# A change to a kernel

A Trainium2 kernel in Tile for eight cores. Each change is traced through the code before it is run; then its result is given, and at the end why.

## The inputs

From the reference program:

~~~python
kernel_name = 'mk_conv_attn_hybrid_d2_conv_nchw256_r2_5fb6e2'
~~~

The reference program's inputs, by name, type and shape, before any split over the cores:

~~~text
x: bfloat16 [8, 128, 32, 32]
L0_conv_bn_gamma: bfloat16 [128]
L0_conv_bn_beta: bfloat16 [128]
L0_conv_bn_mean: bfloat16 [128]
L0_conv_bn_var: bfloat16 [128]
L0_conv_dw_w: bfloat16 [128]
L0_conv_pw_w: bfloat16 [384, 128]
L0_conv_out_w: bfloat16 [128, 128]
L0_conv_out_b: bfloat16 [128]
L1_attn_w_qkv: bfloat16 [384, 128]
L1_attn_w_proj: bfloat16 [128, 128]
L1_attn_qn_w: bfloat16 [2]
L1_attn_kn_w: bfloat16 [2]
L1_ffn_Wr: bfloat16 [128, 8]
L1_ffn_br: bfloat16 [8]
L1_ffn_W1: bfloat16 [8, 128, 128]
L1_ffn_b1: bfloat16 [8, 128]
L1_ffn_g1: bfloat16 [8, 128]
L1_ffn_be1: bfloat16 [8, 128]
L1_ffn_m1: bfloat16 [8, 128]
L1_ffn_v1: bfloat16 [8, 128]
L1_ffn_W2: bfloat16 [8, 128, 128]
L1_ffn_b2: bfloat16 [8, 128]
L1_ffn_g2: bfloat16 [8, 128]
L1_ffn_be2: bfloat16 [8, 128]
L1_ffn_m2: bfloat16 [8, 128]
L1_ffn_v2: bfloat16 [8, 128]
L1_ffn_Wo: bfloat16 [8, 128, 128]
L1_ffn_bo: bfloat16 [8, 128]
~~~

## The kernel

This version passes the check below.

~~~python
from contextlib import ExitStack
import ml_dtypes
import numpy as np
from concourse import mybir
F32 = mybir.dt.float32
BF = mybir.dt.bfloat16
ALU = mybir.AluOpType
ACTF = mybir.ActivationFunctionType
AX = mybir.AxisListType
NB = 8
EARLY = 3
LANES = 5
DMAFROM = 2
GROUPS = [list(range(8))]
RING = (3, 2)
MB = 3
SAFE = 60.0
GUARD = 2
def input_shard_spec():
    return {"x": (("core_a", "core_b", "hbm"), None, None, None)}
def _consts():
    p = np.arange(128)
    ident = np.eye(128)
    qmask = ((p[:, None] % 32) // 2 == np.arange(16)[None, :]) * 1.0
    onehot = (p[:, None] // 32 == np.arange(4)[None, :]) * 1.0
    j = np.arange(64)
    m1 = (64 + j[None, :] >= p[:, None]) * 1.0
    m0 = (j[None, :] >= (p[:, None] % 64)) * 1.0
    a = np.concatenate([ident, qmask, onehot, m0, m1], axis=1)
    kt = np.arange(8)
    sel = ((p % 32)[:, None, None] == 4 * kt[None, :, None] + (p // 32)[None, None, :]) * 1.0
    pk = np.where((p >= 32) & (p < 40), p - 32, p)
    sel8 = np.broadcast_to((pk[:, None, None] == kt[None, :, None]), (128, 8, 128)) * 1.0
    return (
        a.astype(ml_dtypes.bfloat16),
        sel.reshape(128, 1024).astype(ml_dtypes.bfloat16),
        sel8.reshape(128, 1024).astype(ml_dtypes.bfloat16),
        sel8[:8].reshape(8, 1024).astype(np.float32),
    )
def kernel(tc, ins, outs):
    nc = tc.nc
    V, S, PE, G = nc.vector, nc.scalar, nc.tensor, nc.gpsimd
    ca, csel, csel8, csel8f = _consts()
    d_ca = nc.inline_tensor(ca, name="k_ca")
    d_sel = nc.inline_tensor(csel, name="k_sel")
    d_sel8 = nc.inline_tensor(csel8, name="k_sel8")
    d_sel8f = nc.inline_tensor(csel8f, name="k_sel8f")
    d_cm = nc.inline_tensor(np.triu(np.full((128, 128), -1e30), 1).astype(ml_dtypes.bfloat16), name="k_cm")
    d_r = [nc.dram_tensor("r_bounce%d" % i, [4, 32, 128], BF) for i in range(NB)]
    x = ins["x"]
    out = outs[0].rearrange("b c h w -> c b (h w)")
    with (
        tc.sbuf_pool(name="const", bufs=1) as cp,
        tc.sbuf_pool(name="work", bufs=2) as wp,
        tc.psum_pool(name="misc", bufs=1) as mp,
        ExitStack() as fast,
    ):
        turn = [0]
        slow = [False]
        e0p = fast.enter_context(tc.sbuf_pool(name="e0", bufs=6))
        ep = fast.enter_context(tc.sbuf_pool(name="eoff", bufs=5))
        sp = fast.enter_context(tc.psum_pool(name="sring", bufs=1))
        op = fast.enter_context(tc.psum_pool(name="opool", bufs=1))
        def scap():
            return RING[turn[0] % len(RING)]
        def sbank():
            n, i = scap(), turn[0] % len(RING)
            turn[0] += 1
            return sp.tile([128, n, 512], F32, tag="S%d" % i, name="S"), n
        lane = ["f"]
        def misc(shape, dt=F32):
            return mp.tile(shape, dt, tag="m" + lane[0], name="m")
        x_sb = cp.tile([128, 1024], BF, name="x_sb")
        bnp = cp.tile([128, 5], BF, name="bnp")
        pw_ld = cp.tile([128, 3, 128], BF, name="pw_ld")
        c_a = cp.tile([128, ca.shape[1]], BF, name="c_a")
        bn = [ins["L0_conv_bn_" + k].rearrange("(p o) -> p o", o=1) for k in ("var", "gamma", "beta", "mean")]
        bn.append(ins["L0_conv_dw_w"].rearrange("(p o) -> p o", o=1))
        S.dma_start(out=x_sb[:], in_=x.rearrange("b c h w -> (b c) (h w)"))
        nc.sync.dma_start(out=bnp[:, 0:1], in_=bn[0])
        G.dma_start(out=bnp[:, 1:2], in_=bn[1])
        nc.sync.dma_start(out=pw_ld[:], in_=ins["L0_conv_pw_w"].rearrange("(a p) c -> p a c", p=128))
        S.dma_start(out=bnp[:, 4:5], in_=bn[4])
        G.dma_start(out=bnp[:, 2:3], in_=bn[2])
        nc.sync.dma_start(out=c_a[:], in_=d_ca[:, :])
        S.dma_start(out=bnp[:, 3:4], in_=bn[3])
        sel = cp.tile([128, 8, 128], BF, name="sel")
        G.dma_start(out=sel[:], in_=d_sel[:, :].rearrange("p (a b) -> p a b", a=8))
        wo_ld = cp.tile([128, 2, 128], BF, name="wo_ld")
        nc.sync.dma_start(out=wo_ld[:, 0, :], in_=ins["L0_conv_out_w"][:, :])
        nc.sync.dma_start(out=wo_ld[:, 1, :], in_=ins["L1_attn_w_proj"][:, :])
        pads = cp.tile([128, 128], BF, name="pads")
        V.memset(pads[:], 0.0)
        nc.sync.dma_start(out=pads[0:1, :], in_=ins["L0_conv_out_b"].rearrange("(o p) -> o p", o=1))
        wq_ld = cp.tile([128, 3, 128], BF, name="wq_ld")
        nc.sync.dma_start(out=wq_ld[:], in_=ins["L1_attn_w_qkv"].rearrange("(a p) c -> p a c", p=128))
        sel8 = cp.tile([128, 8, 128], BF, name="sel8")
        nc.sync.dma_start(out=sel8[:], in_=d_sel8[:, :].rearrange("p (a b) -> p a b", a=8))
        qkw = cp.tile([128, 2, 2], BF, name="qkw")
        for i, k in enumerate(("qn", "kn")):
            nc.sync.dma_start(out=qkw[:, i, :], in_=ins[f"L1_attn_{k}_w"][:].partition_broadcast(128))
        wr = cp.tile([128, 8], BF, name="wr")
        nc.sync.dma_start(out=wr[:], in_=ins["L1_ffn_Wr"][:, :])
        brb = cp.tile([128, 8], BF, name="brb")
        nc.sync.dma_start(out=brb[:], in_=ins["L1_ffn_br"][:].partition_broadcast(128))
        bop = cp.tile([128, 128], BF, name="bop")
        V.memset(bop[:], 0.0)
        nc.sync.dma_start(out=bop[0:8, :], in_=ins["L1_ffn_bo"][:, :])
        sel8f = cp.tile([8, 8, 128], F32, name="sel8f")
        nc.sync.dma_start(out=sel8f[:], in_=d_sel8f[:, :].rearrange("p (a b) -> p a b", a=8))
        p8 = cp.tile([8, 10, 128], BF, name="p8")
        for i, k in enumerate(("v1", "v2", "g1", "g2", "b1", "b2", "m1", "m2", "be1", "be2")):
            nc.sync.dma_start(out=p8[:, i, :], in_=ins["L1_ffn_" + k][:, :])
        wl = []
        for k in ("W1", "W2", "Wo"):
            w = cp.tile([128, 8, 128], BF, name="ld_" + k)
            nc.sync.dma_start(out=w[:], in_=ins["L1_ffn_" + k].rearrange("e d h -> d e h"))
            wl.append(w)
        W1l, W2l, Wo = wl
        ident = c_a[:, 0:128]
        qmask = c_a[:, 128:144]
        onehot = c_a[:, 144:148]
        m0 = c_a[:, 148:212]
        m1 = c_a[:, 212:276]
        Kt = cp.tile([128, 1024], BF, name="Kt")
        V6o = cp.tile([128, 8, 64, 6], BF, name="V6o")
        V6d = [cp.tile([128, 4, 16, 6], BF, name=f"V6d{i}") for i in range(4)]
        T = cp.tile([128, 8, 128], F32, name="T")
        wTp = [cp.tile([128, 128], BF, name=f"wTp{i}") for i in range(2)]
        G.memset(V6o[:], 1.0)
        for i in range(4):
            G.memset(V6d[i][:], 0.0)
            G.memset(V6d[i][0:64, :, 0:8, 2:3], 1.0)
            G.memset(V6d[i][64:128, :, 8:16, 2:3], 1.0)
            G.memset(V6d[i][:, :, :, 5:6], 1.0)
        for i in range(2):
            G.memset(wTp[i][:], 0.0)
        eps5 = cp.tile([128, 1], F32, name="eps5")
        V.memset(eps5[:], 1e-5)
        eps6 = cp.tile([128, 1], F32, name="eps6")
        V.memset(eps6[:], 1e-6)
        eps3 = cp.tile([128, 1], F32, name="eps3")
        V.memset(eps3[:], 1e-3)
        S.preload_act_table_set("natural_log_exp_and_others")
        def rsqrt(out_ap, in_ap, eps, shape, scale=1.0):
            n = in_ap.shape[0]
            tmp = wp.tile(shape, F32, tag="rs%d%s" % (shape[1], lane[0]), name="rs")
            S.activation(tmp[0:n], in_ap, ACTF.Ln, bias=eps[0:n], scale=scale)
            S.activation(out_ap, tmp[0:n], ACTF.Exp, scale=-0.5)
        bnf = cp.tile([128, 8], F32, name="bnf")
        rsqrt(bnf[:, 0:1], bnp[:, 0:1], eps5, [128, 1])
        V.tensor_tensor(bnf[:, 1:2], bnp[:, 1:2], bnp[:, 4:5], ALU.mult)
        V.tensor_tensor(bnf[:, 2:3], bnf[:, 0:1], bnf[:, 1:2], ALU.mult)
        V.tensor_tensor(bnf[:, 3:4], bnp[:, 3:4], bnf[:, 2:3], ALU.mult)
        V.tensor_tensor(bnf[:, 4:5], bnp[:, 2:3], bnp[:, 4:5], ALU.mult)
        V.tensor_tensor(bnf[:, 5:6], bnf[:, 4:5], bnf[:, 3:4], ALU.subtract)
        xn = cp.tile([128, 1024], BF, name="xn")
        V.tensor_scalar(xn[:], x_sb[:], bnf[:, 2:3], bnf[:, 5:6], ALU.mult, ALU.add)
        pwT = cp.tile([128, 4, 3, 32], BF, name="pwT")
        tp = misc([128, 3, 128], BF)
        for a in range(3):
            PE.transpose(tp[:, a, :], pw_ld[:, a, :], ident)
        V.tensor_copy(pwT[:].rearrange("p n k c -> p (n k c)"), tp[:].rearrange("p a c -> p (a c)"))
        Q0 = cp.tile([128, 1024], BF, name="Q0")
        K0 = cp.tile([128, 1024], BF, name="K0")
        V0 = cp.tile([128, 8, 128], BF, name="V0")
        pw3 = cp.tile([128, 3, 128], BF, name="pw3")
        for kind in range(3):
            V.tensor_copy(pw3[:, kind, :].rearrange("p (n c) -> p n c", n=4), pwT[:, :, kind, :])
        for kind, dst in ((1, K0), (0, Q0)):
            ps, _ = sbank()
            for h in range(2):
                PE.matmul(ps[:, h, :], lhsT=pw3[:, kind, :], rhs=xn[:, 512 * h : 512 * h + 512], start=True, stop=True)
            (S.copy if kind == 1 else V.tensor_copy)(dst[:].rearrange("p (a b) -> p a b", a=2), ps[:, 0:2, :])
        ps, _ = sbank()
        for t in range(8):
            PE.matmul(ps[:, t // 4, 128 * (t % 4) : 128 * (t % 4) + 128], lhsT=xn[:, 128 * t : 128 * t + 128], rhs=pw3[:, 2, :], start=True, stop=True)
        S.copy(V0[:].rearrange("p (a b) c -> p a (b c)", a=2), ps[:, 0:2, :])
        wqkvT = cp.tile([128, 384], BF, name="wqkvT")
        woT = cp.tile([128, 2, 128], BF, name="woT")
        def late_weights():
            tp = misc([128, 2, 128], BF)
            for a in range(2):
                PE.transpose(tp[:, a, :], wo_ld[:, a, :], ident)
            S.copy(woT[:], tp[:])
            tp = misc([128, 3, 128], BF)
            for a in range(3):
                PE.transpose(tp[:, a, :], wq_ld[:, a, :], ident)
            S.copy(wqkvT[:], tp[:].rearrange("p a c -> p (a c)"))
        prod = cp.tile([128, 2], F32, name="qkprod")
        qmw = cp.tile([128, 16], F32, name="qmw")
        zero = cp.tile([128, 384], BF, name="zero")
        V.memset(zero[:], 0.0)
        def make_qmw():
            V.tensor_tensor(prod[:], qkw[:, 0, :], qkw[:, 1, :], ALU.mult)
            par = cp.tile([128, 2], F32, name="par")
            V.tensor_reduce(par[:], ident.rearrange("p (a d) -> p d a", d=2), AX.X, ALU.add)
            V.tensor_tensor(par[:], par[:], prod[:], ALU.mult)
            col = cp.tile([128, 1], F32, name="qcol")
            V.tensor_reduce(col[:], par[:], AX.X, ALU.add)
            V.tensor_scalar(qmw[:], qmask, col[:], float(1.0 / np.sqrt(2.0)), ALU.mult, ALU.mult)
            G.tensor_copy(qmx[:], qmw[:, :, None].to_broadcast([128, 16, 128]))
        qmx = cp.tile([128, 16, 128], BF, name="qmx")
        shc = cp.tile([128, 2, 8], F32, name="shc")
        def fold_ffn():
            sc = cp.tile([8, 2, 128], F32, name="ffsc")
            sh = cp.tile([8, 2, 128], BF, name="ffsh")
            tmp = cp.tile([8, 2, 128], F32, name="fftmp")
            rsqrt(sc[:].rearrange("p a b -> p (a b)"), p8[:, 0:2, :].rearrange("p a b -> p (a b)"), eps3, [8, 256])
            V.tensor_tensor(sc[:], sc[:], p8[:, 2:4, :], ALU.mult)
            V.tensor_tensor(tmp[:], p8[:, 4:6, :], p8[:, 6:8, :], ALU.subtract)
            V.tensor_tensor(tmp[:], tmp[:], sc[:], ALU.mult)
            V.tensor_tensor(tmp[:], tmp[:], p8[:, 8:10, :], ALU.add)
            yield
            for l, (Wl, Ws) in enumerate(((W1l, W1l), (W2l, W2l))):
                for hf in range(2):
                    yield
                    ps = misc([128, 4, 128])
                    for e in range(4):
                        PE.matmul(ps[:, e, :], lhsT=sel8f[:, 4 * hf + e, :], rhs=sc[:, l, :], start=True, stop=True)
                    V.tensor_tensor(Ws[:, 4 * hf : 4 * hf + 4, :], Wl[:, 4 * hf : 4 * hf + 4, :], ps[:], ALU.mult)
            ps = misc([128, 2, 8])
            for l in range(2):
                PE.matmul(ps[:, l, :], lhsT=tmp[:, l, :], rhs=sel8f[:, :, 0], start=True, stop=True)
            V.tensor_copy(shc[:], ps[:])
        INV = float(1.0 / np.sqrt(32.0))
        units0 = [(n, h) for h in range(2) for n in range(4)]
        E0s = {}
        def cpy(b):
            return S.copy if b < EARLY else V.tensor_copy
        def qk0(b, lo, cnt):
            q = slice(128 * b, 128 * b + 128)
            ps, _ = sbank()
            us = units0[lo : lo + cnt]
            for i in range(4):
                for u, (n, h) in enumerate(us):
                    r = slice(32 * n, 32 * n + 32)
                    kt = 4 * h + i
                    PE.matmul(ps[:, u, 128 * i : 128 * i + 128], lhsT=K0[r, 128 * kt : 128 * kt + 128], rhs=Q0[r, q], start=True, stop=True)
            return ps
        def exp0(b, lo, cnt, ps):
            if lo == 0:
                E0s[b] = e0p.tile([128, 8, 512], BF, tag="E0", name="E0")
            S.activation(E0s[b][:, lo : lo + cnt, :], ps[:, 0:cnt, :], ACTF.Exp, scale=INV)
        def L0(b, both):
            E0 = E0s[b]
            D = misc([128, 128])
            for u, (n, h) in enumerate(units0):
                for i in range(4):
                    kt = 4 * h + i
                    PE.matmul(D[:, 32 * n + 4 * kt : 32 * n + 4 * kt + 4], lhsT=E0[:, u, 128 * i : 128 * i + 128], rhs=onehot, start=True, stop=True)
            yield
            R = wp.tile([128, 128], BF, tag="R", name="R")
            with nc.allow_low_precision(reason="softmax weights are bf16"):
                V.reciprocal(R[:], D[:])
            yield
            tp = misc([128, 128], BF)
            PE.transpose(tp[:], R[:], ident)
            RT = wp.tile([128, 128], BF, tag="RT", name="RT")
            cpy(b)(RT[:], tp[:])
            yield
            if b < DMAFROM or slow[0]:
                for u, (n, h) in enumerate(units0):
                    if both:
                        lane[0] = "fm"[u % 2]
                    ps = misc([128, 512])
                    r = slice(32 * n, 32 * n + 32)
                    for i in range(4):
                        PE.matmul(ps[:, 128 * i : 128 * i + 128], lhsT=sel[r, 4 * h + i, :], rhs=RT[r, :], start=True, stop=True)
                    V.tensor_tensor(E0[:, u, :], E0[:, u, :], ps[:], ALU.mult)
                    if not both or u % 2:
                        yield
            else:
                nc.sync.dma_start(out=d_r[b].rearrange("y k q -> k y q"), in_=RT[:])
                RB = e0p.tile([128, 4, 8, 128], BF, tag="RB", name="RB", bufs=1)
                for yy in range(4):
                    nc.sync.dma_start(
                        out=RB[32 * yy : 32 * yy + 32].rearrange("p n k q -> p (n k q)"),
                        in_=d_r[b][yy].rearrange("k q -> (k q)").partition_broadcast(32),
                    )
                yield 0 if b == 2 else 8
                for h in range(2):
                    E4 = E0[:, 4 * h : 4 * h + 4, :].rearrange("p n (i q) -> p n i q", i=4)
                    V.tensor_tensor(E4, E4, RB[:, :, 4 * h : 4 * h + 4, :], ALU.mult)
                yield
            O = misc([128, 4, 32])
            for n in range(4):
                for kt in range(8):
                    PE.matmul(
                        O[:, n, :], lhsT=E0[:, 4 * (kt // 4) + n, 128 * (kt % 4) : 128 * (kt % 4) + 128], rhs=V0[:, kt, 32 * n : 32 * n + 32],
                        start=(kt == 0), stop=(kt == 7),
                    )
            Os = wp.tile([128, 128], BF, tag="Os", name="Os")
            cpy(b)(Os[:], O[:].rearrange("p n c -> p (n c)"))
            yield
            tp = misc([128, 128], BF)
            PE.transpose(tp[:], Os[:], ident)
            OTs = wp.tile([128, 128], BF, tag="OTs", name="OTs")
            cpy(b)(OTs[:], tp[:])
            yield
            return OTs
        def layernorm(src, dst, tag):
            st = wp.tile([128, 6], F32, tag="st" + tag, name="st")
            mv = wp.tile([128, 2], F32, tag="mv" + tag, name="mv")
            V.bn_stats(st[:], src)
            V.bn_aggr(mv[:], st[:])
            rstd = wp.tile([128, 1], F32, tag="rstd" + tag, name="rstd")
            rsqrt(rstd[:], mv[:, 1:2], eps5, [128, 1])
            if dst is not None:
                V.tensor_copy(dst, src)
                src = dst
            y = wp.tile([128, 128], BF, tag=tag, name="lny")
            V.tensor_scalar(y[:], src, mv[:, 0:1], rstd[:], ALU.subtract, ALU.mult)
            yield
            tp = misc([128, 128], BF)
            PE.transpose(tp[:], y[:], ident)
            yT = wp.tile([128, 128], BF, tag=tag + "T", name="lnyT")
            V.tensor_copy(yT[:], tp[:])
            yield
            return yT
        Qms, sts = {}, {}
        def prep(b, OTs):
            q = slice(128 * b, 128 * b + 128)
            t = misc([128, 128])
            PE.matmul(t[:], lhsT=x_sb[:, q], rhs=ident, start=True, stop=False)
            PE.matmul(t[:], lhsT=sel8[:, 0, :], rhs=pads[:], start=False, stop=False)
            PE.matmul(t[:], lhsT=OTs[:], rhs=woT[:, 0, :], start=False, stop=True)
            yT = yield from layernorm(t[:], T[:, b, :], "ln1")
            qkv = misc([128, 512])
            PE.matmul(qkv[:, 0:384], lhsT=yT[:], rhs=wqkvT[:], start=True, stop=True)
            ydup = wp.tile([128, 2, 64], BF, tag="ydup", name="ydup")
            G.tensor_copy(ydup[:], yT[:, None, 0:64].to_broadcast([128, 2, 64]))
            PE.matmul(qkv[:, 384:512], lhsT=ydup[:].rearrange("p a b -> p (a b)"), rhs=wqkvT[:, 256:384], start=True, stop=True)
            yield
            qk3 = qkv[:, 0:256].rearrange("p (h d) -> p h d", d=2)
            sq = wp.tile([128, 128, 2], F32, tag="sq", name="sq")
            qks = wp.tile([128, 256], F32, tag="qks", name="qks")
            V.tensor_copy(qks[:], qkv[:, 0:256])
            qk3 = qks[:].rearrange("p (h d) -> p h d", d=2)
            vv = wp.tile([128, 2, 128], BF, tag="vv", name="vv")
            cpy(b)(vv[:], qkv[:, 256:512].rearrange("p (a b) -> p a b", a=2))
            V.tensor_tensor(sq[:], qk3, qk3, ALU.mult)
            ss = wp.tile([128, 128], F32, tag="ss", name="ss")
            V.tensor_tensor(ss[:], sq[:, :, 0], sq[:, :, 1], ALU.add)
            rr = wp.tile([128, 128], F32, tag="rr", name="rr")
            rsqrt(rr[:], ss[:], eps6, [128, 128], scale=0.5)
            yield
            v4 = vv[:, 0, :].rearrange("p (h d) -> p h d", d=2)
            vd = V6d[b % 4]
            v5 = vv[:, 0, :].rearrange("p (g s d) -> p g s d", g=4, d=2)
            v6 = vv[:, 1, :].rearrange("p (g s d) -> p g s d", g=4, d=2)
            G.tensor_copy(vd[0:64, :, 0:8, 0:2], v5[0:64, :, 0:8, :])
            G.tensor_copy(vd[64:128, :, 8:16, 0:2], v6[64:128, :, 8:16, :])
            G.tensor_copy(vd[:].rearrange("p g s c -> p (g s) c")[:, :, 3:5], v4)
            G.tensor_copy(V6o[:, b, :, 0:2], v4)
            G.tensor_copy(V6o[:, b, :, 3:5], v4)
            qkn = wp.tile([128, 256], BF, tag="qkn", name="qkn")
            V.tensor_tensor(
                qkn[:].rearrange("p (h d) -> p h d", d=2), qk3, rr[:, :, None].to_broadcast([128, 128, 2]), ALU.mult
            )
            yield
            tp = misc([128, 2, 128], BF)
            PE.transpose(tp[:, 0, :], qkn[:, 0:128], ident)
            PE.transpose(tp[:, 1, :], qkn[:, 128:256], ident)
            qT = wp.tile([128, 128], BF, tag="qT", name="qT")
            V.tensor_copy(qT[:], tp[:, 0, :])
            cpy(b)(Kt[:, q], tp[:, 1, :])
            Qm = wp.tile([128, 16, 128], BF, tag="Qm", name="Qm", bufs=4)
            V.tensor_tensor(Qm[:], qT[:, None, :].to_broadcast([128, 16, 128]), qmx[:], ALU.mult)
            Qms[b] = Qm
            yield
        def front(b, both=False):
            OTs = yield from L0(b, both)
            yield from prep(b, OTs)
        ctx = {}
        def groups():
            for b in range(NB):
                a0, a1 = list(range(4)), list(range(8))
                off = [(kt, j, g) for kt in range(b) for j in range(4) for g in range(4)]
                seq = []
                cap = yield ("begin", b, None)
                while b == 1 and off:
                    us, off = off[:cap], off[cap:]
                    cap = yield ("off", b, us)
                while a0 or a1:
                    if cap == 2 and a0 or not a1:
                        us, a0 = a0[:2], a0[2:]
                        kind = "a0"
                    else:
                        us, a1 = a1[:cap], a1[cap:]
                        kind = "a1"
                    cap = yield (kind, b, us)
                while off:
                    us, off = off[:cap], off[cap:]
                    cap = yield ("off", b, us)
        def qk(kind, b, us):
            kd = 128 * b
            Qm = Qms[b]
            ps, _ = sbank()
            for i, u in enumerate(us):
                if kind == "a0":
                    r = slice(32 * u, 32 * u + 32)
                    for half in range(2):
                        PE.matmul(
                            ps[64 * half : 64 * half + 64, i, :], lhsT=Kt[r, kd : kd + 64],
                            rhs=Qm[r, 8 * half : 8 * half + 8, 0:64], start=True, stop=True,
                            tile_position=(32 * u, 64 * half), skip_group_check=True,
                        )
                elif kind == "a1":
                    g, jj = u % 4, u // 4
                    r = slice(32 * g, 32 * g + 32)
                    PE.matmul(ps[:, i, :], lhsT=Kt[r, kd : kd + 128], rhs=Qm[r, 8 * jj : 8 * jj + 8, 64:128], start=True, stop=True)
                else:
                    kt, j, g = u
                    r = slice(32 * g, 32 * g + 32)
                    PE.matmul(ps[:, i, :], lhsT=Kt[r, 128 * kt : 128 * kt + 128], rhs=Qm[r, 4 * j : 4 * j + 4, :], start=True, stop=True)
            return ps
        def begin(b):
            ctx[b] = [None, None, 0]
        def exps(kind, b, us, ps):
            n = len(us)
            if kind != "off" and ctx[b][1] is None:
                ctx[b][1] = wp.tile([128, 2, 4, 8, 128], BF, tag="Ed", name="Ed", bufs=1)
            Ed = ctx[b][1]
            if kind == "a0":
                Ea = wp.tile([128, 2, 512], BF, tag="Ea", name="Ea")
                S.activation(Ea[:, 0:n, :], ps[:, 0:n, :], ACTF.Exp)
                with tc.high_priority(offset=2000):
                    for jj in range(2):
                        V.tensor_tensor(
                            Ed[:, jj, us[0] : us[0] + n, :, 0:64].rearrange("p g s q -> p (g s) q"),
                            Ea[:, 0:n, :].rearrange("p g (s q) -> p (g s) q", q=64),
                            m0[:, None, :].to_broadcast([128, 8 * n, 64]), ALU.mult,
                        )
                return None
            if kind == "a1":
                eu = Ed[:].rearrange("p j g s q -> p (j g) s q")
                dst = eu[:, us[0] : us[0] + n, :, 64:128].rearrange("p u s q -> p (u s) q")
                S.activation(dst, ps[:, 0:n, :].rearrange("p u (s q) -> p (u s) q", q=64), ACTF.Exp)
                with tc.high_priority(offset=2000):
                    V.tensor_tensor(dst, dst, m1[:, None, :].to_broadcast([128, 8 * n, 64]), ALU.mult)
                return None
            E = ep.tile([128, 3, 512], BF, tag="E", name="E")
            S.activation(E[:, 0:n, :], ps[:, 0:n, :], ACTF.Exp)
            return E
        def zero_o(b):
            o = op.tile([128, 64, 6], F32, tag="o", name="o")
            PE.matmul(o[:].rearrange("p h c -> p (h c)"), lhsT=zero[:, 0:128], rhs=zero[:], start=True, stop=False, skip_group_check=True)
            ctx[b][0] = o
        def pvs(kind, b, us, E):
            o, Ed, _ = ctx[b]
            if kind != "off":
                ctx[b][2] += len(us)
                if ctx[b][2] == 12:
                    for s in range(16):
                        for g in range(4):
                            h = 16 * g + s
                            PE.matmul(o[:, h, :], lhsT=Ed[:, s // 8, g, s % 8, :], rhs=V6d[b % 4][:, g, s, :], start=False, stop=False, skip_group_check=True)
                return
            for i, (kt, j, g) in enumerate(us):
                for k in range(4):
                    h = 16 * g + 4 * j + k
                    PE.matmul(o[:, h, :], lhsT=E[:, i, 128 * k : 128 * k + 128], rhs=V6o[:, kt, h, :], start=False, stop=False, skip_group_check=True)
        def evac(b):
            o = ctx[b][0]
            osb = wp.tile([128, 64, 3], F32, tag="osb", name="osb", bufs=4)
            V.tensor_copy(osb[0:64], o[0:64, :, 0:3])
            (S.copy if b == NB - 1 else V.tensor_copy)(osb[64:128], o[64:128, :, 3:6])
            return osb
        def last_experts(lT, lga):
            h = [[wp.tile([128, 4, 128], BF, tag="lh%d%d" % (l, i), name="lh", bufs=1) for i in range(2)] for l in range(2)]
            def layer(l):
                for i in range(2):
                    ps, _ = sbank()
                    for e in range(4):
                        ee = 4 * i + e
                        PE.matmul(
                            ps[:, 0, 128 * e : 128 * e + 128], lhsT=(W2l if l else W1l)[:, ee, :],
                            rhs=(h[0][i][:, e, :] if l else lT[:]), start=True, stop=True,
                        )
                    yield ps
            def act(l, i, ps):
                for e in range(4):
                    ee = 4 * i + e
                    z = ps[:, 0, 128 * e : 128 * e + 128]
                    if i == 0:
                        V.tensor_scalar(h[l][i][:, e, :], z, shc[:, l, ee : ee + 1], 0.0, ALU.add, ALU.max)
                    else:
                        S.activation(h[l][i][:, e, :], z, ACTF.Relu, bias=shc[:, l, ee : ee + 1])
            p1 = list(layer(0))
            act(0, 0, p1[0])
            act(0, 1, p1[1])
            gs = wp.tile([128, 8], F32, tag="gs", name="gs")
            V.tensor_reduce(gs[:], lga[:].rearrange("p r e -> p e r"), AX.X, ALU.add)
            V.scalar_tensor_tensor(gs[:], gs[:], 0.125, brb[:], ALU.mult, ALU.add)
            gm = wp.tile([128, 4], F32, tag="gm", name="gm")
            V.tensor_reduce(gm[:, 0:1], gs[:], AX.X, ALU.max, negate=True)
            ge = wp.tile([128, 8], F32, tag="ge", name="ge")
            S.activation(ge[:], gs[:], ACTF.Exp, bias=gm[:, 0:1])
            p2 = list(layer(1))
            V.tensor_reduce(gm[:, 1:2], ge[:], AX.X, ALU.add)
            V.reciprocal(gm[:, 2:3], gm[:, 1:2])
            gw = wp.tile([128, 8], BF, tag="gw", name="gw")
            V.tensor_scalar(gw[:], ge[:], gm[:, 2:3], None, ALU.mult)
            lane[0] = "f"
            tp = misc([128, 128], BF)
            PE.transpose(tp[0:8, :], gw[:], ident)
            wT = wTp[(NB - 1) % 2]
            V.tensor_copy(wT[0:8, :], tp[0:8, :])
            act(1, 0, p2[0])
            act(1, 1, p2[1])
            for i in range(2):
                lane[0] = "mf"[i]
                pw = misc([128, 4, 128])
                for e in range(4):
                    PE.matmul(pw[:, e, :], lhsT=sel8[:, 4 * i + e, :], rhs=wT[:], start=True, stop=True)
                V.tensor_tensor(h[1][i][:], h[1][i][:], pw[:], ALU.mult)
            return wT, h[1]
        def mid(b, osb):
            rc = wp.tile([128, 64], F32, tag="rc", name="rc")
            V.reciprocal(rc[:], osb[:, :, 2])
            y = wp.tile([128, 64, 2], BF, tag="y", name="y")
            V.tensor_tensor(y[:], osb[:, :, 0:2], rc[:, :, None].to_broadcast([128, 64, 2]), ALU.mult)
            yield
            tp = misc([128, 128], BF)
            PE.transpose(tp[:], y[:].rearrange("p h d -> p (h d)"), ident)
            yT = wp.tile([128, 128], BF, tag="yT", name="yT")
            V.tensor_copy(yT[:], tp[:])
            pr = misc([128, 128])
            PE.matmul(pr[:], lhsT=yT[:], rhs=woT[:, 1, :], start=True, stop=True)
            V.tensor_tensor(T[:, b, :], T[:, b, :], pr[:], ALU.add)
            yield
            t2b = wp.tile([128, 128], BF, tag="t2b", name="t2b", bufs=3)
            G.tensor_copy(t2b[:], T[:, b, :])
            lT = yield from layernorm(T[:, b, :], None, "ln2")
            lg = misc([128, 8])
            PE.matmul(lg[:], lhsT=lT[:], rhs=wr[:], start=True, stop=True)
            carry = b == GUARD and not slow[0]
            ne = 9 if carry else 8
            lgs = wp.tile([128, ne], F32, tag="lgs%d" % ne, name="lgs", bufs=1 if carry else 2)
            V.tensor_copy(lgs[:, 0:8], lg[:])
            if carry:
                V.tensor_copy(lgs[:, 8:9], okc[:, 4:5])
            lga = wp.tile([128, 8, ne], F32, tag="lga%d" % ne, name="lga", bufs=1 if carry else 2)
            with tc.collective(replica_groups=GROUPS, shared_outs=[lga[:]], sems=1, stream="lg") as cc:
                inc = cc.remote_dma_broadcast_einops(lga[:], lgs[:], remote_sem=cc.sems[0], repeat="R p f -> S p R f")
                cc.wait_inc(cc.sems[0], inc, acquire=[lga[:]])
            yield
            if b == NB - 1 and not slow[0]:
                with tc.manual_schedule(engines={mybir.EngineType.PE, mybir.EngineType.DVE, mybir.EngineType.Activation}):
                    wT, h2 = last_experts(lT, lga)
            else:
                h1 = wp.tile([128, 8, 128], BF, tag="h1", name="h1", bufs=1)
                h2 = wp.tile([128, 8, 128], BF, tag="h2", name="h2", bufs=1)
                for l, (Ws, src, dst) in enumerate(((W1l, None, h1), (W2l, h1, h2))):
                    for hf in range(2):
                        ps = misc([128, 4, 128])
                        for e in range(4):
                            ee = 4 * hf + e
                            PE.matmul(ps[:, e, :], lhsT=Ws[:, ee, :], rhs=(lT[:] if src is None else src[:, ee, :]), start=True, stop=True)
                        for e in range(4):
                            ee = 4 * hf + e
                            V.tensor_scalar(dst[:, ee, :], ps[:, e, :], shc[:, l, ee : ee + 1], 0.0, ALU.add, ALU.max)
                        yield
                gs = wp.tile([128, 8], F32, tag="gs", name="gs")
                V.tensor_reduce(gs[:], lga[:, :, 0:8].rearrange("p r e -> p e r"), AX.X, ALU.add)
                if carry:
                    okm = cp.tile([128, 2], F32, name="okm")
                    V.tensor_reduce(okm[:, 0:1], lga[:, :, 8], AX.X, ALU.min)
                    V.tensor_scalar(okm[:, 1:2], okm[:, 0:1], -1.0, 1.0, ALU.mult, ALU.add)
                    V.tensor_copy(badi[:], okm[:, 1:2])
                V.scalar_tensor_tensor(gs[:], gs[:], 0.125, brb[:], ALU.mult, ALU.add)
                gm = wp.tile([128, 4], F32, tag="gm", name="gm")
                V.tensor_reduce(gm[:, 0:1], gs[:], AX.X, ALU.max, negate=True)
                ge = wp.tile([128, 8], F32, tag="ge", name="ge")
                S.activation(ge[:], gs[:], ACTF.Exp, bias=gm[:, 0:1])
                yield
                V.tensor_reduce(gm[:, 1:2], ge[:], AX.X, ALU.add)
                V.reciprocal(gm[:, 2:3], gm[:, 1:2])
                gw = wp.tile([128, 8], BF, tag="gw", name="gw")
                V.tensor_scalar(gw[:], ge[:], gm[:, 2:3], None, ALU.mult)
                tp = misc([128, 128], BF)
                PE.transpose(tp[0:8, :], gw[:], ident)
                wT = wTp[b % 2]
                V.tensor_copy(wT[0:8, :], tp[0:8, :])
                yield
                for hf in range(2):
                    ps = misc([128, 4, 128])
                    for e in range(4):
                        PE.matmul(ps[:, e, :], lhsT=sel8[:, 4 * hf + e, :], rhs=wT[:], start=True, stop=True)
                    V.tensor_tensor(h2[:, 4 * hf : 4 * hf + 4, :], h2[:, 4 * hf : 4 * hf + 4, :], ps[:], ALU.mult)
                    yield
            ps = misc([128, 128])
            PE.matmul(ps[:], lhsT=t2b[:], rhs=ident, start=True, stop=False)
            PE.matmul(ps[:], lhsT=bop[:], rhs=wT[:], start=False, stop=False)
            for e in range(8):
                PE.matmul(ps[:], lhsT=Wo[:, e, :], rhs=(h2[e // 4][:, e % 4, :] if b == NB - 1 and not slow[0] else h2[:, e, :]), start=False, stop=(e == 7))
            fin = wp.tile([128, 128], BF, tag="fin", name="fin")
            V.tensor_copy(fin[:], ps[:])
            fa = wp.tile([128, 8, 128], BF, tag="fa", name="fa")
            with tc.collective(replica_groups=GROUPS, shared_outs=[fa[:]], sems=1, stream="fin") as cc:
                inc = cc.remote_dma_broadcast_einops(fa[:], fin[:], remote_sem=cc.sems[0], repeat="R p f -> S p R f")
                cc.wait_inc(cc.sems[0], inc, acquire=[fa[:]])
            nc.sync.dma_start(out=out[:, :, 128 * b : 128 * b + 128], in_=fa[:])
            yield
        okc = cp.tile([128, 8], F32, name="okc")
        badi = cp.tile([128, 1], mybir.dt.int32, name="badi")
        def bounds():
            am = wp.tile([128, 3], F32, tag="am", name="am", bufs=1)
            V.tensor_reduce(am[:, 0:1], Q0[:], AX.X, ALU.max, apply_absolute_value=True)
            yield
            V.tensor_reduce(am[:, 1:2], K0[:], AX.X, ALU.max, apply_absolute_value=True)
            V.tensor_tensor(am[:, 2:3], am[:, 0:1], am[:, 1:2], ALU.mult)
            av = wp.tile([128, 128], BF, tag="av", name="av", bufs=1)
            V.tensor_copy(av[:], am[:, 2:3].to_broadcast([128, 128]))
            ps = misc([128, 4])
            PE.matmul(ps[:], lhsT=av[:], rhs=onehot, start=True, stop=True)
            V.tensor_scalar(okc[:, 0:4], ps[:], INV, SAFE, ALU.mult, ALU.is_le)
            V.tensor_reduce(okc[:, 7:8], prod[:], AX.X, ALU.max, apply_absolute_value=True)
            V.tensor_scalar(okc[:, 5:6], okc[:, 7:8], float(np.sqrt(2.0)), SAFE, ALU.mult, ALU.is_le)
            V.tensor_reduce(okc[:, 6:7], okc[:, 0:4], AX.X, ALU.min)
            V.tensor_tensor(okc[:, 4:5], okc[:, 6:7], okc[:, 5:6], ALU.min)
            yield
        def safe_path(zp, zs, zo):
            cm = zp.tile([128, 128], BF, tag="cm", name="cm", bufs=1)
            nc.sync.dma_start(out=cm[:], in_=d_cm[:, :])
            def scores0(b):
                q = slice(128 * b, 128 * b + 128)
                mx = zp.tile([128, 4, 2, 16], BF, tag="mx", name="mx")
                for lo in range(0, 8, 3):
                    ps = zs.tile([128, 3, 512], F32, tag="zs", name="zs")
                    for i, (n, h) in enumerate(units0[lo : lo + 3]):
                        r = slice(32 * n, 32 * n + 32)
                        PE.matmul(ps[:, i, :], lhsT=Q0[r, q], rhs=K0[r, 512 * h : 512 * h + 512], start=True, stop=True)
                    for i, (n, h) in enumerate(units0[lo : lo + 3]):
                        V.tensor_reduce(mx[:, n, h, :], ps[:, i, :].rearrange("p (y x) -> p y x", x=32), AX.X, ALU.max)
                tp = misc([128, 128], BF)
                PE.transpose(tp[:], mx[:].rearrange("p n h y -> p (n h y)"), ident)
                mT = zp.tile([128, 128], BF, tag="mT", name="mT")
                V.tensor_scalar(mT[:], tp[:], -1.0, None, ALU.mult)
                E0s[b] = E0 = zp.tile([128, 8, 512], BF, tag="zE0", name="zE0")
                for lo in range(0, 8, 3):
                    ps = zs.tile([128, 3, 512], F32, tag="zs", name="zs")
                    us = units0[lo : lo + 3]
                    for i in range(4):
                        for u, (n, h) in enumerate(us):
                            r = slice(32 * n, 32 * n + 32)
                            kt = 4 * h + i
                            o = ps[:, u, 128 * i : 128 * i + 128]
                            PE.matmul(o, lhsT=K0[r, 128 * kt : 128 * kt + 128], rhs=Q0[r, q], start=True, stop=False, skip_group_check=True)
                            PE.matmul(o, lhsT=sel[r, kt, :], rhs=mT[r, :], start=False, stop=True, skip_group_check=True)
                    S.activation(E0[:, lo : lo + len(us), :], ps[:, 0 : len(us), :], ACTF.Exp, scale=INV)
            def attend(b):
                nk = 128 * b + 128
                Qm = Qms[b]
                o = zo.tile([128, 64, 3], F32, tag="zo", name="zo")
                for h in range(64):
                    g, j = h // 16, h % 16
                    r = slice(32 * g, 32 * g + 32)
                    ps = zs.tile([128, 3, 512], F32, tag="zs", name="zs")
                    sc = ps[:].rearrange("p a k -> p (a k)")
                    for c in range(0, nk, 512):
                        e = min(nk, c + 512)
                        PE.matmul(sc[:, c:e], lhsT=Qm[r, j, :], rhs=Kt[r, c:e], start=True, stop=True)
                    V.tensor_tensor(sc[:, nk - 128 : nk], sc[:, nk - 128 : nk], cm[:], ALU.add)
                    nm = zp.tile([128, 1], F32, tag="nm", name="nm")
                    V.tensor_reduce(nm[:], sc[:, 0:nk], AX.X, ALU.max, negate=True)
                    P = zp.tile([128, 1024], BF, tag="zP", name="zP")
                    S.activation(P[:, 0:nk], sc[:, 0:nk], ACTF.Exp, bias=nm[:])
                    tp = zo.tile([128, 8, 128], BF, tag="zt", name="zt")
                    for kt in range(b + 1):
                        PE.transpose(tp[:, kt, :], P[:, 128 * kt : 128 * kt + 128], ident)
                    PT = zp.tile([128, 8, 128], BF, tag="zPT", name="zPT")
                    V.tensor_copy(PT[:, 0 : b + 1, :], tp[:, 0 : b + 1, :])
                    for kt in range(b + 1):
                        PE.matmul(o[:, h, :], lhsT=PT[:, kt, :], rhs=V6o[:, kt, h, 0:3], start=(kt == 0), stop=(kt == b))
                osb = wp.tile([128, 64, 3], F32, tag="osb", name="osb", bufs=4)
                V.tensor_copy(osb[:], o[:])
                return osb
            for b in range(NB):
                lane[0] = "f"
                scores0(b)
                for _ in front(b, False):
                    pass
                osb = attend(b)
                lane[0] = "m"
                for _ in mid(b, osb):
                    pass
        gi = [0]
        fq = {}
        mq = []
        cur = [0]
        def adv(it):
            it[1] = max(1, it[1] - 1)
            try:
                next(it[0])
                return True
            except StopIteration:
                return False
        def adv_f(b):
            lane[0] = "fm"[b % 2] if b < LANES else "f"
            it = fq[b]
            it[1] = max(1, it[1] - 1)
            try:
                it[2] = gi[0] + (next(it[0]) or 0)
            except StopIteration:
                del fq[b]
        def run_f(b):
            while b in fq:
                adv_f(b)
        def step_m():
            lane[0] = "m"
            if mq and not adv(mq[0]):
                mq.pop(0)
            return bool(mq)
        def run_m():
            while step_m():
                pass
        def step_f():
            for b in sorted(fq)[: 2 if min(fq, default=NB) < 4 else 1]:
                if gi[0] >= fq[b][2]:
                    adv_f(b)
        FS, MS = 14, 16
        mq.append([fold_ffn(), 6, "fold"])
        mq.append([bounds(), 2, "bounds"])
        l0q = [b for b in range(NB)]
        def l0_exps(b):
            lo = 0
            while lo < 8:
                cnt = min(scap(), 8 - lo)
                with tc.high_priority(offset=4000):
                    ps = qk0(b, lo, cnt)
                exp0(b, lo, cnt, ps)
                lo += cnt
            fq[b] = [front(b, b == 0), FS, 0]
            l0q.remove(b)
        l0_exps(0)
        late_weights()
        l0_exps(1)
        make_qmw()
        for b in (0, 1, 0, 1, 0, 1, 0, 0, 0, 0):
            adv_f(b)
        while 0 in fq or 1 in fq:
            for b in (0, 1):
                if b in fq:
                    adv_f(b)
        for b in range(2, 6):
            l0_exps(b)
            if b == 2:
                for _ in range(4):
                    adv_f(2)
        stream = groups()
        pend = []
        hist = []
        total = {b: 5 + (16 * b * 2 + 4) // 5 for b in range(NB)}
        left = [sum(total.values())]
        started, over = [False], [False]
        l0_wait, gap = [], [0]
        def fill():
            while not over[0] and len(pend) < 2:
                if l0_wait and gap[0] >= 1:
                    gap[0] = 0
                    b, lo = l0_wait[0]
                    cnt = min(scap(), 8 - lo)
                    with tc.high_priority(offset=4000):
                        ps = qk0(b, lo, cnt)
                    pend.append(("L0", b, (lo, cnt), ps))
                    l0_wait[0][1] += cnt
                    if l0_wait[0][1] >= 8:
                        l0_wait.pop(0)
                    continue
                gap[0] += 1
                try:
                    kind, b, us = stream.send(scap()) if started[0] else next(stream)
                    started[0] = True
                    if kind == "begin":
                        run_f(b)
                        begin(b)
                        if b + 6 < NB:
                            l0_wait.append([b + 6, 0])
                        continue
                except StopIteration:
                    over[0] = True
                    break
                with tc.high_priority(offset=4000):
                    ps = qk(kind, b, us)
                pend.append((kind, b, us, ps))
        def flush(hist):
            for k2, b2, us2, E2 in hist:
                if ctx[b2][0] is None:
                    if b2 > 0:
                        finish(b2 - 1)
                    zero_o(b2)
                pvs(k2, b2, us2, E2)
        def finish(b):
            with tc.high_priority(offset=4000):
                osb = evac(b)
            mq.append([mid(b, osb), MS, "m%d" % b])
        fill()
        seen = -1
        bad = []
        while pend:
            kind, b, us, ps = pend.pop(0)
            if kind == "L0":
                exp0(b, us[0], us[1], ps)
                if us[0] + us[1] == 8:
                    fq[b] = [front(b, b == 0), FS, 0]
                fill()
                continue
            if b != seen:
                seen, bleft = b, total[b]
                if b == NB - 1:
                    while any(it[2] == "m%d" % GUARD for it in mq):
                        step_m()
                    bad.append(nc.values_load(badi[0:1, 0:1], min_val=0, max_val=1))
            cur[0] = b
            E = exps(kind, b, us, ps)
            fill()
            flush(hist)
            hist = [(kind, b, us, E)]
            urgent = sum(it[1] for k, it in fq.items() if k <= b + 2)
            todo = sum(it[1] for it in mq) + MS * max(0, 6 - b)
            n = -(-urgent * 4 // (3 * max(1, bleft)))
            if b <= 2:
                n = max(n, 4)
            m = max(1, -(-todo // max(1, left[0] - 4)))
            bleft -= 1
            gi[0] += 1
            left[0] -= 1
            for _ in range(n):
                step_f()
            for _ in range(m if b >= 2 else 0):
                step_m()
        flush(hist)
        finish(NB - 1)
        run_m()
        fast.close()
        slow[0] = True
        with tc.If(bad[0] > 0):
            with (
                tc.sbuf_pool(name="zsb", bufs=2) as zp,
                tc.psum_pool(name="zsc", bufs=1) as zs,
                tc.psum_pool(name="zout", bufs=1) as zo,
            ):
                safe_path(zp, zs, zo)
~~~

## The check

Each version is built for the chip and then run in the instruction-level simulator with its race detector on. The run must end, and the outputs must be finite and agree with the reference within bounds. A version can fail by a data race, a semaphore race, a deadlock, NaN or inf, wrong values, a read of memory that it has not written, or a refusal by the build. The simulator fills memory that was never written with NaN and refuses most reads of bytes that still belong to an earlier tile. Tile gives a tile its slot at its first write; tiles of one tag take their slots in the order in which the code first writes them, while other ready work may be reordered; a deadlock over slots is found when the kernel is built.

## Change 1, to the kernel above

~~~diff
--- before.py
+++ after.py
@@ -10,7 +10,7 @@
 NB = 8
 EARLY = 3
 LANES = 5
-DMAFROM = 2
+DMAFROM = 3
 GROUPS = [list(range(8))]
 RING = (3, 2)
 MB = 3
@@ -231,12 +231,11 @@
         def qk0(b, lo, cnt):
             q = slice(128 * b, 128 * b + 128)
             ps, _ = sbank()
-            us = units0[lo : lo + cnt]
-            for i in range(4):
-                for u, (n, h) in enumerate(us):
+            for u in range(cnt):
+                kt = lo + u
+                for n in range(4):
                     r = slice(32 * n, 32 * n + 32)
-                    kt = 4 * h + i
-                    PE.matmul(ps[:, u, 128 * i : 128 * i + 128], lhsT=K0[r, 128 * kt : 128 * kt + 128], rhs=Q0[r, q], start=True, stop=True)
+                    PE.matmul(ps[:, u, 128 * n : 128 * n + 128], lhsT=K0[r, 128 * kt : 128 * kt + 128], rhs=Q0[r, q], start=True, stop=True)
             return ps
         def exp0(b, lo, cnt, ps):
             if lo == 0:
@@ -245,10 +244,9 @@
         def L0(b, both):
             E0 = E0s[b]
             D = misc([128, 128])
-            for u, (n, h) in enumerate(units0):
-                for i in range(4):
-                    kt = 4 * h + i
-                    PE.matmul(D[:, 32 * n + 4 * kt : 32 * n + 4 * kt + 4], lhsT=E0[:, u, 128 * i : 128 * i + 128], rhs=onehot, start=True, stop=True)
+            for kt in range(8):
+                for n in range(4):
+                    PE.matmul(D[:, 32 * n + 4 * kt : 32 * n + 4 * kt + 4], lhsT=E0[:, kt, 128 * n : 128 * n + 128], rhs=onehot, start=True, stop=True)
             yield
             R = wp.tile([128, 128], BF, tag="R", name="R")
             with nc.allow_low_precision(reason="softmax weights are bf16"):
@@ -260,15 +258,15 @@
             cpy(b)(RT[:], tp[:])
             yield
             if b < DMAFROM or slow[0]:
-                for u, (n, h) in enumerate(units0):
+                for kt in range(8):
                     if both:
-                        lane[0] = "fm"[u % 2]
+                        lane[0] = "fm"[kt % 2]
                     ps = misc([128, 512])
-                    r = slice(32 * n, 32 * n + 32)
-                    for i in range(4):
-                        PE.matmul(ps[:, 128 * i : 128 * i + 128], lhsT=sel[r, 4 * h + i, :], rhs=RT[r, :], start=True, stop=True)
-                    V.tensor_tensor(E0[:, u, :], E0[:, u, :], ps[:], ALU.mult)
-                    if not both or u % 2:
+                    for n in range(4):
+                        r = slice(32 * n, 32 * n + 32)
+                        PE.matmul(ps[:, 128 * n : 128 * n + 128], lhsT=sel[r, kt, :], rhs=RT[r, :], start=True, stop=True)
+                    V.tensor_tensor(E0[:, kt, :], E0[:, kt, :], ps[:], ALU.mult)
+                    if not both or kt % 2:
                         yield
             else:
                 nc.sync.dma_start(out=d_r[b].rearrange("y k q -> k y q"), in_=RT[:])
@@ -280,14 +278,14 @@
                     )
                 yield 0 if b == 2 else 8
                 for h in range(2):
-                    E4 = E0[:, 4 * h : 4 * h + 4, :].rearrange("p n (i q) -> p n i q", i=4)
+                    E4 = E0[:, 4 * h : 4 * h + 4, :].rearrange("p i (n q) -> p n i q", n=4)
                     V.tensor_tensor(E4, E4, RB[:, :, 4 * h : 4 * h + 4, :], ALU.mult)
                 yield
             O = misc([128, 4, 32])
             for n in range(4):
                 for kt in range(8):
                     PE.matmul(
-                        O[:, n, :], lhsT=E0[:, 4 * (kt // 4) + n, 128 * (kt % 4) : 128 * (kt % 4) + 128], rhs=V0[:, kt, 32 * n : 32 * n + 32],
+                        O[:, n, :], lhsT=E0[:, kt, 128 * n : 128 * n + 128], rhs=V0[:, kt, 32 * n : 32 * n + 32],
                         start=(kt == 0), stop=(kt == 7),
                     )
             Os = wp.tile([128, 128], BF, tag="Os", name="Os")
@@ -641,15 +639,15 @@
                 E0s[b] = E0 = zp.tile([128, 8, 512], BF, tag="zE0", name="zE0")
                 for lo in range(0, 8, 3):
                     ps = zs.tile([128, 3, 512], F32, tag="zs", name="zs")
-                    us = units0[lo : lo + 3]
-                    for i in range(4):
-                        for u, (n, h) in enumerate(us):
+                    cnt = min(3, 8 - lo)
+                    for u in range(cnt):
+                        kt = lo + u
+                        for n in range(4):
                             r = slice(32 * n, 32 * n + 32)
-                            kt = 4 * h + i
-                            o = ps[:, u, 128 * i : 128 * i + 128]
+                            o = ps[:, u, 128 * n : 128 * n + 128]
                             PE.matmul(o, lhsT=K0[r, 128 * kt : 128 * kt + 128], rhs=Q0[r, q], start=True, stop=False, skip_group_check=True)
                             PE.matmul(o, lhsT=sel[r, kt, :], rhs=mT[r, :], start=False, stop=True, skip_group_check=True)
-                    S.activation(E0[:, lo : lo + len(us), :], ps[:, 0 : len(us), :], ACTF.Exp, scale=INV)
+                    S.activation(E0[:, lo : lo + cnt, :], ps[:, 0:cnt, :], ACTF.Exp, scale=INV)
             def attend(b):
                 nk = 128 * b + 128
                 Qm = Qms[b]
~~~

### Trace

1. The hunks, in order.
 - `DMAFROM` 2 → 3: block 2 of the first attention leaves the `d_r`/`RB` path for the `misc` PSUM path (tags "mf", "mm").
 - `qk0`: each bank `ps[:, u, :]` (tags S0, S1) now holds one key tile `kt = lo + u` for four heads `n`. Before, it held one head for four key tiles.
 - `L0`, `D`: the slice of `E0` becomes `[kt, 128*n]`.
 - `L0`, normalisation: one `misc` bank per `kt`, with four heads in it.
 - `L0`, DMA branch: the view `"p i (n q) -> p n i q"`.
 - `L0`, `O`: `lhsT` becomes `E0[:, kt, 128 * n ...]`.
 - `scores0` in the safe path: the same new layout in the `zs` banks, with `cnt` in place of `us`.

2. `DMAFROM = 3`. Block 2 now takes `if b < DMAFROM`, so `d_r[2]` and its `RB` are not written or read. The `yield 0 if b == 2 else 8` keeps a dead case. Block 2 now makes eight `misc` tiles with one yield each. The four `adv_f(2)` calls after `l0_exps(2)` cover `D`, `R`, `RT` and the first normalised bank. The rest runs in `step_f`, or in `run_f(2)` at "begin". `RB` with `bufs=1` is first written by block 3 and waits only for its own DMA. Block 2 uses lane "fm"[0] = "f". No slot of a later tile is held across these yields, because each `ps` is read by its `V.tensor_tensor` before the yield. This closes.

3. Layout consistency. Writer: `ps[:, u, 128*n]` with `kt = lo + u`, then `E0s[b][:, lo : lo + cnt, :]`, so `E0[:, kt, 128n + q]` holds keys of tile `kt` and head `n`.
 - First trip: `scap()` = 3, `lo` = 0, so kt is 0, 1, 2. Next the cap is 2, kt 3 and 4. Then the cap is 3, `cnt` = min(3, 3) = 3, kt 5, 6, 7. All eight are written.
 - `D` column `32n + 4kt + y` from `E0[:, kt, 128n:128n+128]`: right, with `onehot` unchanged.
 - After the transpose, `RT` row is `32n + 4kt + y`; `sel[r, kt, :]` picks `4*kt + p//32` within the quadrant of `n`: right.
 - DMA branch: `E0[:, 4h:4h+4, :]` read as i = kt − 4h, then n, q, gives `[p, n, i, q]`, as does `RB[:, :, 4h:4h+4, :]`. The in-place view has equal input and output positions.
 - `O`: `E0[:, kt, 128n...]` against `V0[:, kt, 32n...]`: right for kt = 0 and kt = 7 alike.
 The values agree in intent everywhere, so layout gives no fault.

4. `qk0` on the PE array. The new inner loop is `for n in range(4): r = slice(32 * n, 32 * n + 32)` with `PE.matmul(ps[:, u, 128 * n : 128 * n + 128], lhsT=K0[r, ...], rhs=Q0[r, q], start=True, stop=True)`. The operands start at SBUF partitions 0, 32, 64 and 96. The Trainium skill's page on TensorE says that the row tile follows from where `lhsT` and `rhs` start, so the four are row tiles (0,0), (32,0), (64,0), (96,0), and that such matmuls run concurrently, about 4 ns apart in start.
 Which bank do they write? `ps` is `[128, n, 512]` F32, so each `u` is 512 × 4 = 2048 bytes, exactly one bank. For u = 0 the four outputs are columns 0–127, 128–255, 256–383 and 384–511 of that one bank, on all four quadrants. Four different row tiles therefore write one bank × quadrant in immediate succession.

5. Does the old order show the contrast? `units0` is `(n, h)`, so bank `u` took only head `n` of its unit. With lo = 0, cnt = 3 the heads 0, 1, 2 went to banks 0, 1, 2, and the loop over `i` came back to each bank with the same row tile. No bank saw two row tiles. The second attention keeps this: "off" and "a1" put one `g` in each bank `i`, and "a0" puts one `u` in each bank, its two halves differing only in column tile. `attend` uses a single `r` for a whole tile.

6. Question: does anything order the four writes? They are all on the tensor queue, inside one tile, at disjoint columns, with no reader between them. Tile orders two TensorE instructions by the queue only, and its stated exception is writes from different row tiles into one bank. The Trainium skill's PSUM page says the same of the hardware: different row tiles are not able to access the same bank at once, software must synchronise them, disjoint columns collide as well, and the measured result is error 1004 at four or more columns per matmul. Here each matmul writes 128 columns. Start and end in program order do not help, since the streams of 128 columns overlap in time. Nothing in `qk0` places a wait or another engine's access between n = 0 and n = 1. The conflict stands, from the first call `l0_exps(0)`, lo = 0, u = 0.

7. Could the single accumulation flags matter as well? Each matmul has `start=True, stop=True` and its own columns, so clearing the bits of the bank loses no partial sum. That side closes; the ordering does not.

8. The normalisation. `ps = misc([128, 512])` is one bank; the loop issues `lhsT=sel[r, kt, :], rhs=RT[r, :]` for r at 0, 32, 64 and 96 into columns 128n. Same pattern, four row tiles in one bank, no wait between. Before, `r` was fixed per tile. For block 0, `lane` alternates "f" and "m" per `kt`, which separates successive tiles but not the four writes within one. A second instance of the fault, reached by blocks 0, 1 and 2.

9. The safe path. For u = 0 the pairs (K0, sel) of n = 0 accumulate in columns 0–127, then the pairs of n = 1 use another row tile in the same bank. Each pair stays in its own row tile and columns, and n's second matmul follows directly before another `start=True` clears the bits. The bank conflict is there too, but only if the `tc.If` body runs. `cnt = min(3, 8 - lo)` gives 3, 3, 2, so the shapes hold.

10. `D` and `O` contract over 128 partitions, so they occupy the whole array and carry no row tile question.

11. Weighing: the re-indexing is consistent and all operands are legal, so wrong values by layout, unwritten reads and build refusal are not expected. The first fault met, on every schedule, is in `qk0` of block 0: neighbouring matmuls from different row tiles write one PSUM bank with nothing ordering them. The forecast is a PSUM bank conflict reported as a race.

Verdict before the run: it fails with a data race (chance of passing: 8 in 100).

### Result

The version failed with a data race.

~~~text
concourse.bass_interp.WorkerRaceCondition: Worker process crashed during simulation: 1 (exit code 1), 2 (exit code 1), 3 (exit code 1), 4 (exit code 1), 5 (exit code 1), 6 (exit code 1), 7 (exit code 1), 8 (exit code 1)
Worker 1 raised bass_rust.PsumBankConflict: PSUM bank conflict (core 0): PE WRITE(S_255) and the earlier PE WRITE(S_255) both use PSUM bank 5, partitions 0-31, and nothing orders them: the earlier instruction is PE instruction #44 and engine PE is only synchronized with PE instructions through #20. PSUM collision: two Tensor Engine matmuls from different row tiles (stationary operands at SBUF partitions 0 and 32, tiling mode 32x128) write the same PSUM bank quadrant (partitions 0-127 and 0-127) without ordering. The PE array runs different row tiles of one tiling mode concurrently; on trn2 thi [cut]
Prior Instruction I-256 :  PE Matmult wait:S[DVE_88]>=18 out=[dt.float32@S_255_set:[[1024, 128], [1, 128]]] in=[dt.bfloat16@Q0_220_set:[[1024, 32], [1, 128]], dt.bfloat16@K0_221_set:[[1024, 32], [1, 128]]] start_tensor_calc=True stop_tensor_calc=True tile_size=(32, 128) tile_position=(0, 0) ldweights=False  layer=timed_kernel
Current Instruction I-257 :  PE Matmult out=[dt.float32@S_255_set+128:[[1024, 128], [1, 128]]] in=[dt.bfloat16@Q0_220_set+32768:[[1024, 32], [1, 128]], dt.bfloat16@K0_221_set+32768:[[1024, 32], [1, 128]]] start_tensor_calc=True stop_tensor_calc=True tile_size=(32, 128) tile_position=(32, 0) ldweights=False  layer=timed_kernel
Prior Instruction Traceback:
File "kernel.py", line 735, in kernel
l0_exps(0)
File "kernel.py", line 730, in l0_exps
ps = qk0(b, lo, cnt)
File "kernel.py", line 238, in qk0
PE.matmul(ps[:, u, 128 * n : 128 * n + 128], lhsT=K0[r, 128 * kt : 128 * kt + 128], rhs=Q0[r, q], start=True, stop=True)
Curre
~~~

## Trying a fix

Steps 4 and 6 found it: PE WRITE(S_255) I-256 and I-257, row tiles (0, 0) and (32, 0), share PSUM bank 5. Steps 8 and 9 name the siblings. Each bank needs one head; `E0[kt, n]` can stay through strided exp and multiply views.

~~~diff
--- before.py
+++ after.py
@@ -232,14 +232,17 @@
             q = slice(128 * b, 128 * b + 128)
             ps, _ = sbank()
-            for u in range(cnt):
-                kt = lo + u
-                for n in range(4):
+            us = units0[lo : lo + cnt]
+            for i in range(4):
+                for u, (n, h) in enumerate(us):
                     r = slice(32 * n, 32 * n + 32)
-                    PE.matmul(ps[:, u, 128 * n : 128 * n + 128], lhsT=K0[r, 128 * kt : 128 * kt + 128], rhs=Q0[r, q], start=True, stop=True)
+                    kt = 4 * h + i
+                    PE.matmul(ps[:, u, 128 * i : 128 * i + 128], lhsT=K0[r, 128 * kt : 128 * kt + 128], rhs=Q0[r, q], start=True, stop=True)
             return ps
         def exp0(b, lo, cnt, ps):
             if lo == 0:
                 E0s[b] = e0p.tile([128, 8, 512], BF, tag="E0", name="E0")
-            S.activation(E0s[b][:, lo : lo + cnt, :], ps[:, 0:cnt, :], ACTF.Exp, scale=INV)
+            for u, (n, h) in enumerate(units0[lo : lo + cnt]):
+                dst = E0s[b][:, 4 * h : 4 * h + 4, 128 * n : 128 * n + 128]
+                S.activation(dst, ps[:, u, :].rearrange("p (i q) -> p i q", i=4), ACTF.Exp, scale=INV)
         def L0(b, both):
             E0 = E0s[b]
@@ -259,13 +262,14 @@
             yield
             if b < DMAFROM or slow[0]:
-                for kt in range(8):
+                for u, (n, h) in enumerate(units0):
                     if both:
-                        lane[0] = "fm"[kt % 2]
+                        lane[0] = "fm"[u % 2]
                     ps = misc([128, 512])
-                    for n in range(4):
-                        r = slice(32 * n, 32 * n + 32)
-                        PE.matmul(ps[:, 128 * n : 128 * n + 128], lhsT=sel[r, kt, :], rhs=RT[r, :], start=True, stop=True)
-                    V.tensor_tensor(E0[:, kt, :], E0[:, kt, :], ps[:], ALU.mult)
-                    if not both or kt % 2:
+                    r = slice(32 * n, 32 * n + 32)
+                    for i in range(4):
+                        PE.matmul(ps[:, 128 * i : 128 * i + 128], lhsT=sel[r, 4 * h + i, :], rhs=RT[r, :], start=True, stop=True)
+                    Eu = E0[:, 4 * h : 4 * h + 4, 128 * n : 128 * n + 128]
+                    V.tensor_tensor(Eu, Eu, ps[:].rearrange("p (i q) -> p i q", i=4), ALU.mult)
+                    if not both or u % 2:
                         yield
             else:
@@ -640,13 +644,15 @@
                 for lo in range(0, 8, 3):
                     ps = zs.tile([128, 3, 512], F32, tag="zs", name="zs")
-                    cnt = min(3, 8 - lo)
-                    for u in range(cnt):
-                        kt = lo + u
-                        for n in range(4):
+                    us = units0[lo : lo + 3]
+                    for i in range(4):
+                        for u, (n, h) in enumerate(us):
                             r = slice(32 * n, 32 * n + 32)
-                            o = ps[:, u, 128 * n : 128 * n + 128]
+                            kt = 4 * h + i
+                            o = ps[:, u, 128 * i : 128 * i + 128]
                             PE.matmul(o, lhsT=K0[r, 128 * kt : 128 * kt + 128], rhs=Q0[r, q], start=True, stop=False, skip_group_check=True)
                             PE.matmul(o, lhsT=sel[r, kt, :], rhs=mT[r, :], start=False, stop=True, skip_group_check=True)
-                    S.activation(E0[:, lo : lo + cnt, :], ps[:, 0:cnt, :], ACTF.Exp, scale=INV)
+                    for u, (n, h) in enumerate(us):
+                        dst = E0[:, 4 * h : 4 * h + 4, 128 * n : 128 * n + 128]
+                        S.activation(dst, ps[:, u, :].rearrange("p (i q) -> p i q", i=4), ACTF.Exp, scale=INV)
             def attend(b):
                 nk = 128 * b + 128
~~~

Every bank in `qk0`, the normalisation and `scores0` now takes one row tile, while `E0` keeps key tile then head, as `D`, `RB` and `O` read it. The eight units cover 2 × 4 × 4 blocks once each. No tile grows. The risks are the strided activation views, eight exponentials per block in place of four, and the new interleaving of block 2 under `DMAFROM = 3`, which the first fault hid. These look small. Chance of passing: 88 in 100.

The patched version passed the check.

The pass confirms that one row tile per PSUM bank cures the race in `qk0`, with the key-tile layout of `E0` and `DMAFROM = 3` kept; the version was not run on a chip. The grouping of four heads in a bank is given up. "in place of four" does not hold in `scores0`, where eight exponentials replace three, nor for block 7 on the fast path, whose `qk0` trips in `fill` all meet a cap of 3, so that eight replace three there too. No run tested the hunks of the normalisation or `scores0` alone.

## Why change 1 failed

Different row tiles of the PE array may run at once, and two of them may not write one PSUM bank and quadrant at the same time, even at disjoint columns. The Trainium skill's PSUM page gives the rule and leaves the ordering to software; Tile adds only queue order. Before the change each bank took one head, hence one row tile. The fault is real on a chip too, since these matmuls write 128 columns.

The trace in hindsight. The forecast was right. Steps 4 to 6 decided it.

One side claim is false. Step 3 starts the first trip at `scap()` = 3. The projections into `K0`, `Q0` and `V0` call `sbank()` three times before `l0_exps(0)`, so `turn[0]` is 3 there and the caps run 2, 3, 2, 3: the trips write kt 0–1, 2–4, 5–6 and 7. The message agrees, since the partition step of 1024 in its output is two banks of 512. All eight key tiles are still written, so the layout conclusion holds.

The second instances, in the normalisation and `scores0`, were not reached by the failing run. The patched version has neither: both places give each bank one head.

To carry over. When a change regroups matmuls of fewer than 128 contraction rows, list for each PSUM bank and 32-partition quadrant of the output the start partitions of the stationary operands: matmuls from two different row tiles in one bank and quadrant, with nothing ordering them, can collide even at disjoint columns.
